# A change to a kernel

A Trainium2 kernel in raw Bass. Each change is traced through the code before it is run; then its result is given, and at the end why.

## The inputs

From the reference program:

~~~python
kernel_name = 'mk_prb_d1_jaxref_r8_e60e9e'
~~~

The reference program's inputs, by name, type and shape:

~~~text
L0_attn_x: float32 [4, 512, 256]
L0_attn_Wq: float32 [2048, 256]
L0_attn_Wk: float32 [2048, 256]
L0_attn_Wv: float32 [2048, 256]
L0_attn_Wa: float32 [2048, 256]
L0_attn_ba: float32 [2048]
L0_attn_Wb: float32 [16, 256]
L0_attn_bb: float32 [16]
L0_attn_conv_q_w: float32 [2048, 1, 4]
L0_attn_conv_q_b: float32 [2048]
L0_attn_conv_k_w: float32 [2048, 1, 4]
L0_attn_conv_k_b: float32 [2048]
L0_attn_conv_v_w: float32 [2048, 1, 4]
L0_attn_conv_v_b: float32 [2048]
L0_attn_Wg: float32 [2048, 256]
L0_attn_ln_g: float32 [128]
L0_attn_ln_b: float32 [128]
L0_attn_Wo: float32 [256, 2048]
L0_ffn_W_router: float32 [256, 8]
L0_ffn_W_gate: float32 [256, 688]
L0_ffn_W_up: float32 [256, 688]
L0_ffn_W_down: float32 [688, 256]
L0_ffn_sA_gate: float32 [256, 8]
L0_ffn_sB_gate: float32 [8, 688]
L0_ffn_sA_up: float32 [256, 8]
L0_ffn_sB_up: float32 [8, 688]
L0_ffn_sA_down: float32 [688, 8]
L0_ffn_sB_down: float32 [8, 256]
L0_ffn_A_gate: float32 [8, 256, 8]
L0_ffn_B_gate: float32 [8, 8, 688]
L0_ffn_A_up: float32 [8, 256, 8]
L0_ffn_B_up: float32 [8, 8, 688]
L0_ffn_A_down: float32 [8, 688, 8]
L0_ffn_B_down: float32 [8, 8, 256]
L0_ffn_expert_bias: float32 [8]
~~~

## The kernel

This version passes the check below. Parts that the changes do not touch are left out, as marked.

~~~python
from contextlib import ExitStack
import concourse.bass as bass
from concourse import mybir
F32 = mybir.dt.float32
ALU = mybir.AluOpType
ACT = mybir.ActivationFunctionType
AX = mybir.AxisListType
B, T, D, H, DH = 4, 512, 256, 16, 128
NP = B * H
NT = B * T
KC = 4
E, R, DFF = 8, 8, 688
C = 16
BL = 4
NB = C // BL
NSUP = T // C
HALO = (KC - 1) * B
NI = 2 * C
LR = E * R + R
NF = (DFF + 127) // 128
FW = (DFF + NF - 1) // NF
FT = [min(FW, DFF - FW * f) for f in range(NF)]
NX = NT // 128
CH = 512
NCH = NT // CH
OFF = [0, 7, 12, 15]
K_SCALE = float(DH) ** -0.5
HALF = NP // 2
PC = 256
NPC = NT // PC
PT_ = PC // B
PSC = PT_ // C
OSC = CH // B // C
# ... lines 34 to 40 left out
NSMALL = WR0 + 2 * E
PIECES = []
# ... lines 43 to 46 left out
NPIECE = [len(x) for x in PIECES]
NXP = 4
NWK = 2 * sum(NPIECE) + 2 * NXP
WK0 = [2 * sum(NPIECE[:m]) for m in range(NB)]
NR = 16
SLOTS = [list(range(0, 5)), list(range(5, 10)), list(range(10, 14)), list(range(14, 18))]
ADD_AT = [[(0, 0), (1, 0), (1, 1), (2, 1), (3, 2)], [(0, 1), (1, 1), (2, 0), (2, 1), (3, 2)],
          [(0, 1), (1, 1), (2, 1), (3, 2)], [(0, 1), (1, 1), (2, 1), (3, 2)]]
NQ = 3 * H // 4
JOBS, FIRST, EXTRA = [], [], []
# ... lines 57 to 59 left out
    more = [("b", 4 * x + 2 * i, 2) for i in range(2)] if x < NQ // 3 else [("a", 2 * (x - NQ // 3), 2)]
    EXTRA.append(range(len(JOBS), len(JOBS) + len(more)))
    JOBS += more
NJ = len(JOBS)
WSLOT = {"q": 0, "k": 1, "v": 2, "a": 3}
TAPS = KC - 1
def build(nc, x_tm, wqT, wkT, wvT, waT, wgT, woT, small, w_gate, w_up, w_down, a_gate, b_gate,
          a_up, b_up, a_down, b_down, out):
    def dram(name, shape):
        return nc.dram_tensor(name, shape, F32, kind="Internal").ap()
# ... lines 70 to 75 left out
    with ExitStack() as ctx:
        def sb(name, shape):
            return ctx.enter_context(nc.sbuf_tensor(name, shape, F32))
        def sem(name):
            return ctx.enter_context(nc.semaphore(name))
        XNT = sb("XNT", [128, 2, HALO + NT])
        SM = sb("SM", [128, NSMALL])
# ... lines 83 to 87 left out
        mask4 = sb("mask4", [128, 4])
        eps = sb("eps", [128, 1])
        NARENA = 48256
        arena = sb("arena", [128, NARENA])
        CW = SM[:, CW0:CW0 + 3 * KC * H].rearrange("p (x i h) -> p x i h", x=3, i=KC)
        CB = SM[:, CB0:CB0 + 3 * H].rearrange("p (x h) -> p x h", x=3)
        BA = SM[:, BA0:BA0 + H]
        BB = SM[:, BB0:BB0 + H]
        LNG, LNB = SM[:, LN0:LN0 + 1], SM[:, LN0 + 1:LN0 + 2]
        WB = SM[:, WB0:WB0 + 2 * H].rearrange("p (c h) -> p c h", c=2)
        EB = SM[:, EB0:EB0 + E]
        WR = SM[:, WR0:WR0 + 2 * E].rearrange("p (c e) -> p c e", c=2)
        pos = [0]
        def take(n):
            pos[0] += n
            assert pos[0] <= NARENA
            return arena[:, pos[0] - n:pos[0]]
        W4 = take(4 * 2 * H * DH).rearrange("p (x c n) -> p x c n", x=4, c=2)
        after_w4 = pos[0]
        KQST = take(PSC * NI * NP)
        KRST = take(PSC * C * NP)
        BVST = take(PSC * C * NP)
        AST = take(PSC * C * NP)
        BETA = take(PSC * C * NP)
        PRE = take(2 * 4 * (HALO + PC)).rearrange("p (s h n) -> p s h n", s=2, h=4)
        ACC = take(3 * 4 * PC).rearrange("p (s h n) -> p s h n", s=3, h=4)
        SIG = take(2 * 4 * PC).rearrange("p (s h n) -> p s h n", s=2, h=4)
        def by_head(tile, h, nh=1, te=1, e=0):
            v = tile.rearrange("p (t e g b h) -> p e g h t b", e=te, g=2, b=B, h=8)[:, e, h // 8]
            return v[:, h % 8:h % 8 + nh]
        pos[0] = 0
        S = take(NP * DH).rearrange("v (p k) -> v p k", p=NP)
        Sr = S.rearrange("v (u a r e) k -> v u r a e k", u=4, a=2, r=4)
        Xf = [take(NI * NP)]
        PTZ = take(4 * 8 * DH).rearrange("r (g s v) -> r g s v", g=4, s=8)
# ... lines 123 to 132 left out
        STR = take(2 * 4 * DH).rearrange("k (s a e v) -> k s a e v", s=2, a=2, e=2)
        Xf.append(take(NI * NP))
        KTBf.insert(0, take(2048))
        X = [x.rearrange("v (i p) -> v i p", p=NP) for x in Xf]
        KTB = [x.rearrange("r (s e k) -> r s e k", s=8, e=2) for x in KTBf]
        KQ = [x.rearrange("k (i p) -> k i p", p=NP) for x in KQf]
        KR = [x.rearrange("k (a t p) -> k a t p", a=2, p=HALF) for x in KRf]
        BV = [x.rearrange("v (t p) -> v t p", p=NP) for x in BVf]
        A = [x.rearrange("v (t p) -> v t p", p=NP) for x in Af]
        W = take(C * NP).rearrange("v (a t p) -> v a t p", a=2, p=HALF)
        PR = take(16 * NP).rearrange("k (i p) -> k i p", p=NP)
        GBD = take(2 * 24 * HALF).rearrange("r (a i p) -> r a i p", a=2, i=24)
        G2 = take(8 * NI * 8).rearrange("r (s i p) -> r s i p", s=8, p=8)
        PPf = take(C * NP)
        PP = PPf.rearrange("v (p t) -> v p t", t=C)
        WHT = PPf[:, 0:256]
        TT = PPf[:, 256:256 + 7 * NP].rearrange("v (a i p) -> v a i p", a=2, i=7)
        KP = take(C * NP).rearrange("k (p t) -> k p t", t=C)
        PTf = take(8 * DH)
        PT = PTf.rearrange("r (s v) -> r s v", s=8)
        OT = take(C * NP)
        SFX = [take(NB * 3 * NP).rearrange("v (m j p) -> v m j p", m=NB, j=3) for _ in range(2)]
        ABL = [take(NB * NP).rearrange("v (m p) -> v m p", m=NB) for _ in range(2)]
        ASF = [take(NB * NP).rearrange("v (m p) -> v m p", m=NB) for _ in range(2)]
        ACH = [take(NP) for _ in range(2)]
        WGT = take(2 * H * DH).rearrange("p (c n) -> p c n", c=2)
        wgt_at = pos[0] - 2 * H * DH
        pos[0] = 0
        WO = take(H * D).rearrange("p (h d) -> p h d", h=H)
        OC = take(OSC * C * NP)
        GATE = take(H * CH).rearrange("p (h n) -> p h n", h=H)
        BASEC = take(4 * D).rearrange("p (q d) -> p q d", q=4)
        SQO = take(2 * CH).rearrange("p (s n) -> p s n", s=2)
        STD = take(2 * CH).rearrange("p (s n) -> p s n", s=2)
        RSTD = take(2 * CH).rearrange("p (s n) -> p s n", s=2)
        NRM = take(2 * CH).rearrange("p (s n) -> p s n", s=2)
        AFF = take(2 * CH).rearrange("p (s n) -> p s n", s=2)
        Z = take(2 * CH).rearrange("p (s n) -> p s n", s=2)
        YT = take(2 * CH).rearrange("p (c n) -> p c n", c=2)
        centre = take(128)
        assert pos[0] <= wgt_at
        pos[0] = after_w4
        XIN = take(NX * D).rearrange("p (n d) -> p n d", n=NX)
        XNf = take(NX * D)
        XN = XNf.rearrange("p (n d) -> p n d", n=NX)
        GT = XNf[:, 0:NX * 64].rearrange("p (n a b) -> p n a b", n=NX, a=E)
        EQ = XNf[:, 1024:1024 + NX * 64].rearrange("p (n a b) -> p n a b", n=NX, a=E)
        WEXP = XNf[:, 2048:2048 + NX * LR].rearrange("p (n l) -> p n l", n=NX)
        HID = XNf[:, 0:NF * CH].rearrange("p (f t) -> p f t", f=NF)
        WG = take(2 * DFF).rearrange("p (c f) -> p c f", c=2)
        WU = take(2 * DFF).rearrange("p (c f) -> p c f", c=2)
        WD = take(NF * D).rearrange("p (f d) -> p f d", f=NF)
        BG = take(DFF)
        BU = take(DFF)
        AD = take(NF * LR).rearrange("p (f l) -> p f l", f=NF)
        AG = take(2 * LR).rearrange("p (c l) -> p c l", c=2)
        AU = take(2 * LR).rearrange("p (c l) -> p c l", c=2)
        BD = take(D)
        WT = take(NT)
        XAG = take(CH)
        XAU = take(CH)
        SG = take(2 * CH).rearrange("p (s t) -> p s t", s=2)
        SQ = SG.rearrange("p s t -> p (s t)")
        HAD = take(CH)
        BASE = take(2 * D).rearrange("p (s d) -> p s d", s=2)
        ST8 = take(8 * NX).rearrange("p (k n) -> p k n", k=8)
        SC = take(NX * E).rearrange("p (n e) -> p n e", n=NX)
        BI = take(NX * E).rearrange("p (n e) -> p n e", n=NX)
        RK = take(NX * E).rearrange("p (n e) -> p n e", n=NX)
        tri = take(E * E).rearrange("p (e f) -> p e f", e=E)
        PS = ctx.enter_context(nc.psum_tensor("PS", [128, 8 * 512], F32))
        def bank(i, n=512, k=1):
            return PS[:, 512 * i:512 * i + n * k]
# ... lines 206 to 214 left out
        had_psum, had_ready = sem("had_psum"), sem("had_ready")
        ffn_psum, base_ready = sem("ffn_psum"), sem("base_ready")
        base_stored = [sem(f"base_stored{i}") for i in range(2)]
        job_full, job_free = sem("job_full"), sem("job_free")
        tap_add, sig_ready, silu_done = sem("tap_add"), sem("sig_ready"), sem("silu_done")
        k_scaled, v_silu, kr_staged = sem("k_scaled"), sem("v_silu"), sem("kr_staged")
        kq_stored, kr_stored, bv_stored, a_stored = sem("kq_stored"), sem("kr_stored"), sem("bv_stored"), sem("a_stored")
        in_ready = [sem(f"in_ready{i}") for i in range(2)]
        zeros, sfx = sem("zeros"), sem("suffix_products")
        up_psum, s_updated, s_scaled = sem("up_psum"), sem("s_updated"), sem("s_scaled")
        st_psum, st_ready, ro_psum, x_ready = sem("st_psum"), sem("st_ready"), sem("ro_psum"), sem("x_ready")
        prod_ready, bcast_psum = sem("prod_ready"), sem("bcast_psum")
        wk_full, wk_free = sem("work_full"), sem("work_free")
        w_ready, x_decayed, wg_ready, x_step = sem("w_ready"), sem("x_decayed"), sem("wg_ready"), sem("x_step")
        what_ready, x_blk = sem("what_ready"), sem("x_block_decayed")
        wht_psum, wht_ready = sem("wht_psum"), sem("wht_ready")
        kp_ready, kt_psum, kt_ready = sem("kp_ready"), sem("kt_psum"), sem("kt_ready")
        p_ready, pt_psum, pt_ready, ptz_ready = sem("p_ready"), sem("pt_psum"), sem("pt_ready"), sem("ptz_ready")
        o_ready, o_stored = sem("o_ready"), sem("o_stored")
        ld_last, ld_wo, oc_in, centre_ready = sem("ld_last"), sem("ld_wo"), sem("oc_in"), sem("centre_ready")
        gate_psum, gate_raw, gate_ready, base_in = sem("gate_psum"), sem("gate_raw"), sem("gate_ready"), sem("base_in")
        cen_psum, squared, var_psum, std = sem("cen_psum"), sem("squared"), sem("var_psum"), sem("std")
        rstd, normed, affine, gated = sem("rstd"), sem("normed"), sem("affine"), sem("gated")
        y_step, y_ready, yt_psum, fin, out_stored = sem("y_step"), sem("y_ready"), sem("yt_psum"), sem("out_tile"), sem("out_stored")
        block = ctx.enter_context(nc.Block())
        x_v = x_tm.rearrange("(n p) d -> p n d", p=128)
        @block.sync
        def _(sp):
            for c in range(4):
                sp.dma_start(XIN[:, 4 * c:4 * c + 4, :], x_v[:, 4 * c:4 * c + 4, :]).then_inc(ld_x[c], 16)
            n_ffn = 0
            for dst, src in ((WG, w_gate.rearrange("(c p) f -> p c f", p=128)),
                             (WU, w_up.rearrange("(c p) f -> p c f", p=128)),
                             (AG, a_gate.rearrange("(c p) l -> p c l", p=128)),
                             (AU, a_up.rearrange("(c p) l -> p c l", p=128)),
                             (BG[0:LR, :], b_gate), (BU[0:LR, :], b_up), (BD[0:LR, :], b_down),
                             (WD[0:FW, 0:NF - 1, :], w_down[0:FW * (NF - 1), :].rearrange("(f p) d -> p f d", p=FW)),
                             (WD[0:FT[-1], NF - 1, :], w_down[FW * (NF - 1):DFF, :]),
                             (AD[0:FW, 0:NF - 1, :], a_down[0:FW * (NF - 1), :].rearrange("(f p) l -> p f l", p=FW)),
                             (AD[0:FT[-1], NF - 1, :], a_down[FW * (NF - 1):DFF, :])):
                sp.dma_start(dst, src).then_inc(ld_ffn, 16)
                n_ffn += 1
            assert n_ffn == 11
# ... lines 258 to 261 left out
            with sp.Fori(0, NCH) as c:
                for q in range(4):
                    sp.wait_ge(base_ready, c * 4 + q + 1)
                    sp.dma_start(base_d[bass.ds(c * CH + 128 * q, 128), :], BASE[:, q % 2, :]).then_inc(base_stored[q % 2], 16)
            def store_chunk(c, which):
                for dst, tile, staged, count, stored in (
                        (kq_d, KQST, silu_done, c * NQ + 2 * NQ // 3 + 3, kq_stored),
                        (kr_d, KRST, kr_staged, c * (NQ // 3) + NQ // 3, kr_stored),
                        (bv_d, BVST, silu_done, c * NQ + NQ + 3, bv_stored),
                        (a_d, AST, job_free, c * NJ + NJ + 8, a_stored))[which]:
                    sp.wait_ge(staged, count)
                    sp.dma_start(dst[bass.ds(c * PSC, PSC)].rearrange("s k x -> k s x"),
                                 tile.rearrange("k (s x) -> k s x", s=PSC)).then_inc(stored, 16)
# ... lines 275 to 277 left out
            def load(n, c):
                for dst, src in ((KQf, kq_d), (KRf, kr_d), (BVf, bv_d), (Af, a_d)):
                    s = src[n] if isinstance(n, int) else src[bass.ds(n, 1)].rearrange("s k x -> k (s x)")
                    sp.dma_start(dst[c], s).then_inc(in_ready[c], 16)
            def store_outputs(n):
                sp.wait_ge(o_ready, n + 2)
                sp.dma_start(o_d[bass.ds(n, 1)].rearrange("s v x -> v (s x)"), OT).then_inc(o_stored, 16)
# ... lines 285 to 310 left out
            sp.dma_start(OC.rearrange("v (s x) -> v s x", s=OSC), o_d[0:OSC].rearrange("s v x -> v s x")).then_inc(oc_in, 16)
            sp.dma_start(BASEC[:, :, :], base_d[0:CH, :].rearrange("(q p) d -> p q d", p=128)).then_inc(base_in, 16)
            with sp.Fori(0, NCH - 1) as c:
                sp.wait_ge(cen_psum, c * H + H)
                sp.dma_start(OC.rearrange("v (s x) -> v s x", s=OSC), o_d[bass.ds(c * OSC + OSC, OSC)].rearrange("s v x -> v s x")).then_inc(oc_in, 16)
                for q in range(4):
                    sp.wait_ge(fin, c * 4 + q + 2)
                    sp.dma_start(out[bass.ds(c * CH + 128 * q, 128), :], BASEC[:, q, :]).then_inc(out_stored, 16)
                sp.wait_ge(out_stored, c * 64 + 64)
                sp.dma_start(BASEC[:, :, :], base_d[bass.ds(c * CH + CH, CH), :].rearrange("(q p) d -> p q d", p=128)).then_inc(base_in, 16)
            for q in range(4):
                sp.wait_ge(fin, (NCH - 1) * 4 + q + 2)
                sp.dma_start(out[(NCH - 1) * CH + 128 * q:(NCH - 1) * CH + 128 * (q + 1), :], BASEC[:, q, :]).then_inc(out_stored, 16)
            sp.wait_ge(out_stored, NCH * 64)
        @block.gpsimd
        def _(pool):
# ... lines 327 to 329 left out
            nc.gpsimd.memset(ones[:, :], 1.0).then_inc(consts, 1)
            nc.gpsimd.memset(eps[:, :], 1e-5).then_inc(consts, 1)
            nc.gpsimd.memset(XNT[:, :, 0:HALO], 0.0).then_inc(consts, 1)
            pool.wait_ge(consts, 5)
# ... lines 334 to 340 left out
        def _(act):
            act.wait_ge(consts, 4)
            for c in range(4):
                act.wait_ge(ln_var, c + 1)
                nc.scalar.activation(ST8[:, 2, 4 * c:4 * c + 4], ST8[:, 1, 4 * c:4 * c + 4], ACT.Sqrt,
                                     bias=eps[:, 0:1], scale=1.0 / D).then_inc(ln_std, 1)
                if c > 0:
                    for k in range(2):
                        act.wait_ge(xnT_psum, 2 * (c - 1) + k + 1)
                        nc.scalar.copy(XNT[:, k, HALO + CH * (c - 1):HALO + CH * c], bank(2 * (c - 1) + k)).then_inc(xnT_ready, 1)
            for k in range(2):
                act.wait_ge(xnT_psum, 6 + k + 1)
                nc.scalar.copy(XNT[:, k, HALO + CH * 3:HALO + CH * 4], bank(6 + k)).then_inc(xnT_ready, 1)
            act.wait_ge(logits, 1)
            nc.scalar.activation(SC[:, :, :], bank(0, 128).rearrange("p (n e) -> p n e", n=NX), ACT.Sigmoid).then_inc(scores, 1)
            for i in range(4):
                act.wait_ge(wT_psum, i + 1)
                nc.scalar.copy(WT[0:LR, CH * i:CH * (i + 1)], bank(1 + i)[0:LR, :]).then_inc(wT_ready, 1)
            with act.Fori(0, NCH) as c:
                for f in range(NF):
# ... lines 361 to 368 left out
            with act.Fori(0, NPC) as c:
                def job(g):
# ... lines 371 to 373 left out
                    if kind in "ab":
# ... lines 375 to 378 left out
                        ins.then_inc(job_free, 1)
                    else:
                        x, h = 4 * "qkv".index(kind) + h0 // 4, h0 % 4
                        nc.scalar.copy(PRE[:, x % 2, h, :], bk[:, 0:HALO + PC])
                        w = "qkv".index(kind)
                        nc.scalar.activation(ACC[:, x % 3, h, :], bk[:, HALO:HALO + PC], ACT.Identity, bias=CB[:, w, h0:h0 + 1],
                                             scale=CW[:, w, KC - 1, h0:h0 + 1]).then_inc(job_free, 1)
                def sigmoid(x):
                    act.wait_ge(tap_add, (c * NQ + x + 1) * (4 * TAPS))
                    nc.scalar.activation(SIG[:, x % 2], ACC[:, x % 3], ACT.Sigmoid).then_inc(sig_ready, 1)
                def stage_keys(x):
                    act.wait_ge(k_scaled, c * (NQ // 3) + x - NQ // 3 + 1)
                    if x == NQ // 3:
                        act.wait_ge(kr_stored, c * 16 + 16)
                    for h in range(4):
                        hh = 4 * (x - NQ // 3) + h
                        ins = nc.scalar.copy(KRST.rearrange("k (s g t b h) -> k g h s t b", s=PSC, g=2, b=B, h=8)[:, hh // 8, hh % 8],
                                             ACC[:, x % 3, h, :].rearrange("k (s t b) -> k s t b", s=PSC, b=B))
                    ins.then_inc(kr_staged, 1)
# ... lines 398 to 418 left out
            with act.Fori(0, NSUP // 2) as i:
                for c in range(2):
# ... lines 421 to 437 left out
                    def decay(k):
                        if k < NR:
                            u, r = divmod(k, 4)
                            act.wait_ge(s_updated, n * NR + k + 1)
                            for a in range(2):
                                for e in range(2):
                                    p = 16 * u + 8 * a + 2 * r + e
                                    ins = nc.scalar.mul(S[:, p, :], S[:, p, :], ACH[c][:, p:p + 1])
                            ins.then_inc(s_scaled, 1)
# ... lines 447 to 449 left out
                    for m in range(NB):
# ... lines 451 to 456 left out
                        if m < 2:
                            act.wait_ge(kt_psum, n * 2 + m + 1)
                            for s in range(4):
                                for e in range(2):
                                    ins = nc.scalar.mul(KTB[c][:, 4 * m + s, e, :], bank(0)[:, DH * s:DH * (s + 1)], maskKT[:, e:e + 1])
                            ins.then_inc(kt_ready, 1)
                    for k in range(2):
                        act.wait_ge(pt_psum, n * 2 + k + 1)
                        nc.scalar.copy(PT[:, 4 * k:4 * k + 4, :], bank(7 * k).rearrange("r (s v) -> r s v", s=4)).then_inc(pt_ready, 1)
                    act.wait_ge(pt_ready, n * 2 + 2)
                    for k in range(2):
                        for g in range(4):
                            nc.scalar.mul(PTZ[:, g, 4 * k:4 * k + 4, :], PT[:, 4 * k:4 * k + 4, :], mask4[:, g:g + 1]).then_inc(ptz_ready, 1)
                    act.wait_ge(x_step, n * C + C)
                    act.wait_ge(o_stored, n * 16 + 16)
                    nc.scalar.copy(OT.rearrange("v (t p) -> v t p", p=NP), X[c].rearrange("v (t e) p -> v e t p", e=2)[:, 1]).then_inc(o_ready, 1)
            act.wait_ge(o_stored, 16 * NSUP + 16)
            for h in range(H):
                act.wait_ge(gate_psum, h + 1)
                nc.scalar.copy(GATE[:, h, :], bank(h % 4)).then_inc(gate_raw, 1)
            def gate_sigmoid(q, count):
                act.wait_ge(gate_raw, count)
                g = GATE[:, 4 * q:4 * q + 4, :]
                nc.scalar.activation(g, g, ACT.Sigmoid).then_inc(gate_ready, 1)
            def project_out(c, more):
                for h in range(H + 4 if more else H + 2):
                    if h < H:
                        act.wait_ge(cen_psum, c * H + h + 1)
                        nc.scalar.activation(SQO[:, h % 2, :], bank(h % 3), ACT.Square).then_inc(squared, 1)
                    if 0 <= h - 1 < H:
                        act.wait_ge(var_psum, c * H + h)
                        nc.scalar.activation(STD[:, (h - 1) % 2, :], bank(4 + (h - 1) % 2), ACT.Sqrt, bias=eps[:, 0:1], scale=1.0 / DH).then_inc(std, 1)
                    if 0 <= h - 2 < H:
                        act.wait_ge(normed, c * H + h - 1)
                        nc.scalar.activation(AFF[:, h % 2, :], NRM[:, h % 2, :], ACT.Identity, bias=LNB, scale=LNG).then_inc(affine, 1)
                    if more and 0 <= h - 4:
                        j = h - 4
                        act.wait_ge(gate_psum, (c + 1) * H + j + 1)
                        act.wait_ge(gated, c * H + j + 1)
                        nc.scalar.copy(GATE[:, j, :], bank(3)).then_inc(gate_raw, 1)
                        if h >= H + 2:
                            q = h - H - 2
                            gate_sigmoid(q, (c + 1) * H + 4 * q + 4)
                act.wait_ge(y_step, c * H + H)
                for dh in range(2):
                    nc.scalar.copy(YT[:, dh, :], bank(6 + dh)).then_inc(y_ready, 1)
                if more:
                    for q in range(2, 4):
                        gate_sigmoid(q, (c + 1) * H + 4 * q + 4)
            for q in range(4):
                gate_sigmoid(q, 4 * q + 4)
            with act.Fori(0, NCH - 1) as c:
                project_out(c, True)
            project_out(NCH - 1, False)
        @block.vector
        def _(dve):
            tt = nc.vector.tensor_tensor
            for c in range(4):
                cs = slice(4 * c, 4 * c + 4)
                dve.wait_ge(ld_x[c], 16)
                nc.vector.tensor_reduce(ST8[:, 0, cs], XIN[:, cs, :], AX.X, ALU.add).then_inc(ln_step, 1)
                dve.wait_ge(ln_step, 5 * c + 1)
                nc.vector.tensor_scalar(ST8[:, 3, cs], ST8[:, 0, cs], -1.0 / D, None, ALU.mult).then_inc(ln_step, 1)
                dve.wait_ge(ln_step, 5 * c + 2)
                tt(XN[:, cs, :], XIN[:, cs, :], ST8[:, 3, cs].unsqueeze(2).to_broadcast([128, 4, D]), ALU.add).then_inc(ln_step, 1)
                dve.wait_ge(ln_step, 5 * c + 3)
                tt(SQ.rearrange("p (n d) -> p n d", n=4), XN[:, cs, :], XN[:, cs, :], ALU.mult).then_inc(ln_step, 1)
                dve.wait_ge(ln_step, 5 * c + 4)
                nc.vector.tensor_reduce(ST8[:, 1, cs], SQ.rearrange("p (n d) -> p n d", n=4), AX.X, ALU.add).then_inc(ln_var, 1)
                dve.wait_ge(ln_std, c + 1)
                nc.vector.reciprocal(ST8[:, 4, cs], ST8[:, 2, cs]).then_inc(ln_step, 1)
                dve.wait_ge(ln_step, 5 * c + 5)
                tt(XN[:, cs, :], XN[:, cs, :], ST8[:, 4, cs].unsqueeze(2).to_broadcast([128, 4, D]), ALU.mult).then_inc(xn_ready, 1)
            dve.wait_ge(consts, 7)
            nc.vector.tensor_reduce(maskG[:, :], ident[:, :].rearrange("r (j p) -> r p j", p=HALF), AX.X, ALU.add).then_inc(masks, 1)
            nc.vector.tensor_reduce(mask8[:, :], ident[:, :].rearrange("r (p t) -> r p t", p=8), AX.X, ALU.add).then_inc(masks, 1)
            nc.vector.tensor_reduce(mask4[:, :], ident[:, :].rearrange("r (g x) -> r g x", g=4), AX.X, ALU.add).then_inc(masks, 1)
            nc.vector.tensor_reduce(maskKT[:, :], ident[:, :].rearrange("r (g e i) -> r e g i", g=4, e=2), AX.XY, ALU.add).then_inc(masks, 1)
            dve.wait_ge(ld_small, 16)
            dve.wait_ge(scores, 1)
            steps = [0]
            def link(ins):
                ins.then_inc(rt_step, 1)
                steps[0] += 1
                dve.wait_ge(rt_step, steps[0])
            link(tt(BI[:, :, :], SC[:, :, :], EB.unsqueeze(1).to_broadcast([128, NX, E]), ALU.add))
            other = BI.unsqueeze(2).to_broadcast([128, NX, E, E])
            own = BI.unsqueeze(3).to_broadcast([128, NX, E, E])
# ... lines 545 to 547 left out
            link(tt(EQ, EQ, tri[:, :, :].unsqueeze(1).to_broadcast([128, NX, E, E]), ALU.mult))
            link(tt(GT, GT, EQ, ALU.add))
            link(nc.vector.tensor_reduce(RK[:, :, :], GT, AX.X, ALU.add))
            link(nc.vector.tensor_scalar(RK[:, :, :], RK[:, :, :], 1.5, None, ALU.is_lt))
            link(tt(RK[:, :, :], RK[:, :, :], SC[:, :, :], ALU.mult))
            link(nc.vector.tensor_reduce(ST8[:, 5, :], RK[:, :, :], AX.X, ALU.add))
            link(nc.vector.tensor_scalar(ST8[:, 5, :], ST8[:, 5, :], 1e-8, None, ALU.add))
            link(nc.vector.reciprocal(ST8[:, 6, :], ST8[:, 5, :]))
            link(nc.vector.tensor_scalar(ST8[:, 6, :], ST8[:, 6, :], 1.0 / R, None, ALU.mult))
            link(tt(RK[:, :, :], RK[:, :, :], ST8[:, 6, :].unsqueeze(2).to_broadcast([128, NX, E]), ALU.mult))
            link(nc.vector.memset(WEXP[:, :, E * R:LR], 1.0 / R))
            link(nc.vector.tensor_copy(WEXP[:, :, 0:E * R].rearrange("p n (e r) -> p n e r", e=E),
                                       RK.unsqueeze(3).to_broadcast([128, NX, E, R])))
            assert steps[0] == 15
            dve.wait_ge(wT_ready, 4)
            nc.vector.nop().then_inc(had_ready, 1)
            with dve.Fori(0, NCH) as c:
                wt = WT[0:LR, bass.ds(c * CH, CH)]
                for k, dst in enumerate((XAG, XAU)):
                    dve.wait_ge(xa_psum, c * 2 + k + 1)
# ... lines 568 to 576 left out
                for q in range(4):
                    dve.wait_ge(ffn_psum, c * 4 + q + 1)
                    dve.wait_ge(base_stored[q % 2], c * 32 + 16 * (q // 2) + 16)
                    tt(BASE[:, q % 2, :], bank(6 + q % 2, D), XIN[:, bass.ds(c * 4 + q, 1), :].rearrange("p a d -> p (a d)"), ALU.add).then_inc(base_ready, 1)
            for _ in range(3):
                nc.vector.nop().then_inc(silu_done, 1)
            with dve.Fori(0, NPC) as c:
                def conv(x):
                    kind = JOBS[FIRST[x]][0]
                    w = "qkv".index(kind)
                    dve.wait_ge(job_free, c * NJ + 8 + FIRST[x] + 4)
                    for i in range(TAPS):
                        for h in range(4):
                            hh = 4 * (x % (NQ // 3)) + h
                            if i > 0:
                                dve.wait_ge(tap_add, (c * NQ + x) * (4 * TAPS) + 4 * (i - 1) + h + 1)
                            acc = ACC[:, x % 3, h, :]
                            nc.vector.scalar_tensor_tensor(acc, PRE[:, x % 2, h, B * i:B * i + PC], CW[:, w, i, hh:hh + 1], acc, ALU.mult, ALU.add).then_inc(tap_add, 1)
                def finish(x):
                    kind, h0, _ = JOBS[FIRST[x]]
# ... lines 597 to 603 left out
                    elif kind == "k":
                        nc.vector.scalar_tensor_tensor(acc, sig, K_SCALE, acc, ALU.mult, ALU.mult).then_inc(k_scaled, 1)
                        dve.wait_ge(k_scaled, c * (NQ // 3) + x - NQ // 3 + 1)
                        tt(by_head(KQST, h0, 4, 2, 0), acc_t, by_head(BETA, h0, 4), ALU.mult).then_inc(silu_done, 1)
# ... lines 608 to 618 left out
            def decays(base, c):
                A4 = Af[c].rearrange("v (m j p) -> v m j p", m=NB, j=BL)
                nc.vector.tensor_copy(SFX[c][:, :, 2, :], A4[:, :, 3, :]).then_inc(sfx, 1)
                tt(SFX[c][:, :, 1, :], A4[:, :, 2, :], A4[:, :, 3, :], ALU.mult).then_inc(sfx, 1)
                dve.wait_ge(sfx, base + 2)
# ... lines 624 to 626 left out
                dve.wait_ge(sfx, base + 4)
                nc.vector.tensor_copy(ASF[c][:, 2, :], ABL[c][:, 3, :]).then_inc(sfx, 1)
                tt(ASF[c][:, 1, :], ABL[c][:, 2, :], ABL[c][:, 3, :], ALU.mult).then_inc(sfx, 1)
                dve.wait_ge(sfx, base + 6)
# ... lines 631 to 633 left out
            def prods(m, j, c):
                t = BL * m + j
                e, hi = 2 * t + 1, 2 * BL * (m + 1)
                tt(PR[:, OFF[j]:OFF[j] + hi - e, :].rearrange("k i (a p) -> k a i p", a=2), KQ[c][:, e:hi, :].rearrange("k i (a p) -> k a i p", a=2),
                   KR[c][:, :, t, :].unsqueeze(2).to_broadcast([128, 2, hi - e, HALF]), ALU.mult).then_inc(prod_ready, 1)
            dve.wait_ge(job_full, NPC * NJ)
            for tile in (PTZ[:, :, :, :], KTBf[1], Xf[0]):
                nc.vector.memset(tile, 0.0).then_inc(zeros, 1)
            dve.wait_ge(bv_stored, 16 * NPC + 16)
            dve.wait_ge(a_stored, 16 * NPC + 16)
            dve.wait_ge(in_ready[0], 64)
            for c in range(2):
                nc.vector.memset(ASF[c][:, NB - 1, :], 1.0).then_inc(zeros, 1)
            dve.wait_ge(zeros, 6)
            decays(0, 0)
            for j in range(BL):
                prods(0, j, 0)
            with dve.Fori(0, NSUP // 2) as i:
                for c in range(2):
# ... lines 653 to 656 left out
                    def mask_piece(m, u):
                        if m < NB - 1:
                            half, a, b = PIECES[m][u]
                            k = WK0[m] + u
                            dve.wait_ge(wk_full, wk + k + 1)
                            tt(GBD[:, half, a - 8:b - 8, :], bank(3 + k % 2)[:, 0:HALF * (b - a)].rearrange("r (i p) -> r i p", p=HALF),
                               maskG[:, :].unsqueeze(1).to_broadcast([128, b - a, HALF]), ALU.mult).then_inc(wk_free, 1)
                        else:
                            k = WK0[m] + u
                            dve.wait_ge(wk_full, wk + k + 1)
                            tt(G2[:, 2 * u:2 * u + 2].rearrange("r s i p -> r (s i) p"), bank(3 + k % 2).rearrange("r (x p) -> r x p", p=8),
                               mask8[:, :].unsqueeze(1).to_broadcast([128, 2 * NI, 8]), ALU.mult).then_inc(wk_free, 1)
                    def add_updates(m, at):
                        for k, x in zip(SLOTS[m], ADD_AT[m]):
                            if x == at and k < NR:
                                u, r = divmod(k, 4)
                                dve.wait_ge(up_psum, n * NR + k + 1)
                                sv = Sr[:, u, r].rearrange("v a e k -> v a (e k)")
                                tt(sv, sv, bank(7).rearrange("v (a x) -> v a x", a=2), ALU.add).then_inc(s_updated, 1)
                    for m in range(NB):
                        hi = 2 * BL * (m + 1)
                        for j in range(BL):
# ... lines 679 to 683 left out
                            tt(Xc[:, e:hi, :], Xc[:, e:hi, :], A[c][:, t, :].unsqueeze(1).to_broadcast([128, hi - e, NP]), ALU.mult).then_inc(x_decayed, 1)
                            for u in range(NPIECE[m] if m < NB - 1 else NXP):
                                if (min(u + 1, BL - 1) if m > 0 else u) == j:
                                    mask_piece(m, u)
                            add_updates(m, (j, 0))
# ... lines 689 to 694 left out
                            if m < NB - 1:
                                prods(m + 1, j, c)
                            else:
                                if j == 0:
                                    dve.wait_ge(in_ready[d], (i + 1 + c) * 64)
# ... lines 700 to 702 left out
                            xs = Xc[:, e:hi, :].rearrange("v i (a p) -> v a i p", a=2)
                            tt(xs, xs, TT[:, :, 0:hi - e, :], ALU.add).then_inc(x_step, 1)
                            add_updates(m, (j, 1))
                        wl = W[:, :, BL * m:BL * m + 3, :]
                        tt(wl, wl, SFX[c][:, m, :, :].rearrange("v j (a p) -> v a j p", a=2), ALU.mult).then_inc(what_ready, 1)
                        if m < NB - 1:
# ... lines 709 to 711 left out
                            for u, (half, a, b) in enumerate(PIECES[m]):
                                k = WK0[m] + NPIECE[m] + u
                                dve.wait_ge(wk_full, wk + k + 1)
                                xs = Xc[:, a:b, HALF * half:HALF * (half + 1)]
                                tt(xs, xs, bank(3 + k % 2)[:, 0:HALF * (b - a)].rearrange("v (i p) -> v i p", p=HALF), ALU.add).then_inc(wk_free, 1)
                            dve.wait_ge(wk_free, wk + WK0[m + 1])
                    dve.wait_ge(what_ready, n * NB + NB)
                    for a in range(2):
                        ps = slice(HALF * a, HALF * (a + 1))
                        tt(PP[:, ps, :].rearrange("v p (m j) -> v m j p", j=BL), W[:, a, :, :].rearrange("v (m j) p -> v m j p", j=BL),
                           ASF[c][:, :, ps].unsqueeze(2).to_broadcast([128, NB, BL, HALF]), ALU.mult).then_inc(p_ready, 1)
                    decays(n * 8 + 8, d)
                    dve.wait_ge(x_ready, n * NR + NR)
                    for u in range(NXP):
                        k = WK0[NB - 1] + NXP + u
                        dve.wait_ge(wk_full, wk + k + 1)
                        xs = X[d][:, :, 16 * u:16 * u + 16].rearrange("v i (a p) -> v a i p", a=2)
                        tt(xs, xs, bank(3 + u).rearrange("v (a i p) -> v a i p", a=2, p=8), ALU.add).then_inc(wk_free, 1)
                    dve.wait_ge(wk_free, wk + NWK)
            nc.vector.nop().then_inc(fin, 1)
            dve.wait_ge(oc_in, 16)
            nc.vector.tensor_scalar(centre, ident[:, :], -1.0 / DH, None, ALU.add).then_inc(centre_ready, 1)
            with dve.Fori(0, NCH) as c:
                for h in range(H + 1):
                    if h < H:
                        dve.wait_ge(std, c * H + h + 1)
                        nc.vector.reciprocal(RSTD[:, h % 2, :], STD[:, h % 2, :]).then_inc(rstd, 1)
                        dve.wait_ge(rstd, c * H + h + 1)
                        tt(NRM[:, h % 2, :], bank(h % 3), RSTD[:, h % 2, :], ALU.mult).then_inc(normed, 1)
                    if h > 0:
                        j = h - 1
                        dve.wait_ge(affine, c * H + j + 1)
                        if j % 4 == 0:
                            dve.wait_ge(gate_ready, c * 4 + j // 4 + 1)
                        if j >= 2:
                            dve.wait_ge(y_step, c * H + j - 1)
                        tt(Z[:, j % 2, :], AFF[:, j % 2, :], GATE[:, j, :], ALU.mult).then_inc(gated, 1)
                dve.wait_ge(base_in, c * 16 + 16)
                for q in range(4):
                    dve.wait_ge(yt_psum, c * 4 + 2 * (q // 2) + 2)
                    tt(BASEC[:, q, :], bank(4 + q // 2)[:, D * (q % 2):D * (q % 2 + 1)], BASEC[:, q, :], ALU.add).then_inc(fin, 1)
        @block.tensor
        def _(pe):
            mm = nc.tensor.matmul
            pe.wait_ge(consts, 7)
            for c in range(4):
                pe.wait_ge(xn_ready, c + 1)
                for k in range(2):
                    for i in range(4):
                        ins = nc.tensor.transpose(bank(2 * c + k)[:, 128 * i:128 * (i + 1)], XN[:, 4 * c + i, 128 * k:128 * (k + 1)], ident[:, :])
                    ins.then_inc(xnT_psum, 1)
            pe.wait_ge(ld_small, 16)
            pe.wait_ge(xnT_ready, 8)
# ... lines 765 to 775 left out
            with pe.Fori(0, NCH) as c:
                xs = [XNT[:, k, bass.ds(c * CH + HALO, CH)] for k in range(2)]
                for j, a in enumerate((AG, AU)):
                    pe.wait_ge(had_ready, c + 1)
# ... lines 780 to 808 left out
            with pe.Fori(0, NPC) as c:
                for g, (kind, h0, nh) in enumerate(JOBS):
                    pe.wait_ge(job_free, c * NJ + g + 1)
                    cols = HALO + PC if kind in "qkv" else PC
                    for k in range(nh):
                        for kt in range(2):
                            if kind == "b":
                                w = WB[:, kt, h0 + k:h0 + k + 1].to_broadcast([128, 128])
                            else:
                                w = W4[:, WSLOT[kind], kt, DH * (h0 + k):DH * (h0 + k + 1)]
                            ins = mm(bank(g % 8)[:, cols * k:cols * (k + 1)], w,
                                     XNT[:, kt, bass.ds(c * PC + (HALO + PC - cols), cols)], start=(kt == 0), stop=(kt == 1))
                    ins.then_inc(job_full, 1)
            def broadcast_products(prod_count):
                pe.wait_ge(prod_ready, prod_count)
                for a in range(2):
                    mm(bank(1 + a).rearrange("v (i p) -> v i p", p=HALF), ones[:, :], PR[:, :, HALF * a:HALF * (a + 1)], start=True, stop=True).then_inc(bcast_psum, 1)
            def key_products(m, u, c):
                half, a, b = PIECES[m][u]
                k = WK0[m] + u
                mm(bank(3 + k % 2)[:, 0:HALF * (b - a)].rearrange("r (i p) -> r i p", p=HALF), KR[c][:, half, BL * m:BL * (m + 1), :].rearrange("k t p -> k (t p)"),
                   KQ[c][:, a:b, HALF * half:HALF * (half + 1)], start=True, stop=True).then_inc(wk_full, 1)
# ... lines 831 to 835 left out
            with pe.Fori(0, NSUP // 2) as i:
                for c in range(2):
# ... lines 838 to 840 left out
                    def update(k):
                        if k < NR:
                            u, r = divmod(k, 4)
                            if k > 0:
                                pe.wait_ge(s_updated, n * NR + k)
                            if u % 2 == 0:
                                pe.wait_ge(ptz_ready, n * 8 + 4 * (u // 2) + r + 1)
                            for a in range(2):
                                s = 2 * u + a
                                ins = mm(bank(7)[:, 256 * a:256 * (a + 1)], PTZ[:, r, s, :], KTB[d][:, s].rearrange("r e k -> r (e k)"), start=True, stop=True)
                            ins.then_inc(up_psum, 1)
                    def read(k):
# ... lines 853 to 868 left out
                        if 0 <= j < NR:
# ... lines 870 to 873 left out
                            for a in range(2):
                                for e in range(2):
                                    q = 2 * a + e
                                    ins = nc.tensor.transpose(bank(6)[:, DH * q:DH * (q + 1)], Sr[:, u, r, a, e, :], ident[:, :])
                            ins.then_inc(st_psum, 1)
                    def products(m, u):
                        k = WK0[m] + u
                        pe.wait_ge(wk_free, wk + k - 1)
                        if m < NB - 1:
                            key_products(m, u, c)
                        else:
                            for a in range(2):
                                s = 2 * u + a
                                ins = mm(bank(3 + k % 2)[:, 256 * a:256 * (a + 1)].rearrange("r (i p) -> r i p", p=8), KP[:, 8 * s:8 * s + 8, :].rearrange("k p t -> k (p t)"),
                                         KQ[d][:, :, 8 * s:8 * s + 8], start=True, stop=True)
                            ins.then_inc(wk_full, 1)
                    for m in range(NB):
                        np_ = NPIECE[m] if m < NB - 1 else NXP
                        for x, k in enumerate(SLOTS[m]):
                            update(k)
# ... lines 894 to 900 left out
                            read(k)
                            late = 1 if m > 0 else 0
                            if x >= late and 2 + x - late < np_:
                                products(m, 2 + x - late)
                        if m < NB - 1:
# ... lines 906 to 918 left out
                            for u in range(2):
                                products(m + 1, u)
                        else:
                            pe.wait_ge(wg_ready, n * C + C)
                            broadcast_products(n * C + C + BL)
# ... lines 924 to 944 left out
            pe.wait_ge(wk_free, NWK * NSUP)
            pe.wait_ge(pt_ready, 2 * NSUP)
            def gate(h, xs, b):
                for kt in range(2):
                    ins = mm(bank(b), WGT[:, kt, DH * h:DH * (h + 1)], xs[kt], start=(kt == 0), stop=(kt == 1))
                ins.then_inc(gate_psum, 1)
            def project_out(c, more):
                for h in range(H + 4 if more else H + 3):
                    if h < H:
                        if h == 0:
                            pe.wait_ge(gate_raw, c * H + H)
                            pe.wait_ge(oc_in, c * 16 + 16)
                        if h >= 3:
                            pe.wait_ge(normed, c * H + h - 2)
                        mm(bank(h % 3).rearrange("v (t b) -> v t b", b=B), centre,
                           OC.rearrange("v (t g b h) -> v g h t b", g=2, b=B, h=8)[:, h // 8, h % 8], start=True, stop=True).then_inc(cen_psum, 1)
                    j = h - 1
                    if 0 <= j < H:
                        if j == 0:
                            pe.wait_ge(fin, c * 4 + 1)
                        if j >= 2:
                            pe.wait_ge(std, c * H + j - 1)
                        pe.wait_ge(squared, c * H + j + 1)
                        mm(bank(4 + j % 2), ones[:, :], SQO[:, j % 2, :], start=True, stop=True).then_inc(var_psum, 1)
                    j = h - 3
                    if 0 <= j < H:
                        pe.wait_ge(gated, c * H + j + 1)
                        for dh in range(2):
                            ins = mm(bank(6 + dh), WO[:, j, 128 * dh:128 * (dh + 1)], Z[:, j % 2, :], start=(j == 0), stop=(j == H - 1))
                        ins.then_inc(y_step, 1)
                    j = h - 4
                    if more and j >= 0:
                        pe.wait_ge(gate_raw, (c + 1) * H + j)
                        gate(j, [XNT[:, kt, bass.ds(c * CH + HALO + CH, CH)] for kt in range(2)], 3)
                pe.wait_ge(y_ready, c * 2 + 2)
                for q in range(4):
                    for dh in range(2):
                        ins = nc.tensor.transpose(bank(4 + q // 2)[:, D * (q % 2) + 128 * dh:D * (q % 2) + 128 * (dh + 1)], YT[:, dh, 128 * q:128 * (q + 1)], ident[:, :])
                    ins.then_inc(yt_psum, 1)
            for h in range(H):
                if h >= 4:
                    pe.wait_ge(gate_raw, h - 3)
                gate(h, [XNT[:, kt, HALO:HALO + CH] for kt in range(2)], h % 4)
            pe.wait_ge(centre_ready, 1)
            pe.wait_ge(ld_wo, 16)
# ... lines 990 to 992 left out
def kernel(**inputs):
# ... lines 994 to 997 left out
    def attn(k):
        return a["L0_attn_" + k]
    def ffn(k):
        return a["L0_ffn_" + k]
    def per_head(v):
        return np.moveaxis(v.reshape(H, DH, -1), 0, -1).reshape(DH, -1)
    def two_tiles(v):
        return v.reshape(2, 128, -1).transpose(1, 0, 2).reshape(128, -1)
    def rows(v):
        return np.broadcast_to(v[None, :], (128, v.shape[0]))
    def lora_a(experts, shared):
        return np.concatenate([experts.transpose(1, 0, 2).reshape(shared.shape[0], -1), shared], axis=1)
    def lora_b(experts, shared):
        return np.concatenate([experts.reshape(-1, shared.shape[1]), shared], axis=0)
    small = np.concatenate(
        [per_head(attn(f"conv_{t}_w").reshape(H * DH, KC)) for t in "qkv"]
        + [per_head(attn(f"conv_{t}_b")) for t in "qkv"]
        + [per_head(attn("ba")), rows(attn("bb")), attn("ln_g")[:, None], attn("ln_b")[:, None],
# ... lines 1016 to 1027 left out
    args = [nc.dram_tensor(k, v.shape, mybir.dt.from_np(v.dtype), kind="ExternalInput").ap() for k, v in arrays.items()]
    args.append(nc.dram_tensor("out", (NT, D), F32, kind="ExternalOutput").ap())
# ... lines 1030 to 1034 left out
~~~

## The check

Each version is built for the chip and then run in the instruction-level simulator with its race detector on. The run must end, and the outputs must be finite and agree with the reference within bounds. A version can fail by a data race, a semaphore race, a deadlock, NaN or inf, wrong values, a read of memory that it has not written, or a refusal by the build. The simulator fills memory that was never written with NaN and refuses most reads of bytes that still belong to an earlier tile.

## Change 1, to the kernel above

~~~diff
--- before.py
+++ after.py
@@ -163,7 +163,6 @@
         GATE = take(H * CH).rearrange("p (h n) -> p h n", h=H)
         BASEC = take(4 * D).rearrange("p (q d) -> p q d", q=4)
         SQO = take(2 * CH).rearrange("p (s n) -> p s n", s=2)
-        STD = take(2 * CH).rearrange("p (s n) -> p s n", s=2)
         RSTD = take(2 * CH).rearrange("p (s n) -> p s n", s=2)
         NRM = take(2 * CH).rearrange("p (s n) -> p s n", s=2)
         AFF = take(2 * CH).rearrange("p (s n) -> p s n", s=2)
@@ -233,7 +232,7 @@
         o_ready, o_stored = sem("o_ready"), sem("o_stored")
         ld_last, ld_wo, oc_in, centre_ready = sem("ld_last"), sem("ld_wo"), sem("oc_in"), sem("centre_ready")
         gate_psum, gate_raw, gate_ready, base_in = sem("gate_psum"), sem("gate_raw"), sem("gate_ready"), sem("base_in")
-        cen_psum, squared, var_psum, std = sem("cen_psum"), sem("squared"), sem("var_psum"), sem("std")
+        cen_psum, squared, var_psum = sem("cen_psum"), sem("squared"), sem("var_psum")
         rstd, normed, affine, gated = sem("rstd"), sem("normed"), sem("affine"), sem("gated")
         y_step, y_ready, yt_psum, fin, out_stored = sem("y_step"), sem("y_ready"), sem("yt_psum"), sem("out_tile"), sem("out_stored")
         block = ctx.enter_context(nc.Block())
@@ -479,16 +478,16 @@
                 g = GATE[:, 4 * q:4 * q + 4, :]
                 nc.scalar.activation(g, g, ACT.Sigmoid).then_inc(gate_ready, 1)
             def project_out(c, more):
-                for h in range(H + 4 if more else H + 2):
+                for h in range(H + 4 if more else H + 1):
                     if h < H:
                         act.wait_ge(cen_psum, c * H + h + 1)
                         nc.scalar.activation(SQO[:, h % 2, :], bank(h % 3), ACT.Square).then_inc(squared, 1)
                     if 0 <= h - 1 < H:
-                        act.wait_ge(var_psum, c * H + h)
-                        nc.scalar.activation(STD[:, (h - 1) % 2, :], bank(4 + (h - 1) % 2), ACT.Sqrt, bias=eps[:, 0:1], scale=1.0 / DH).then_inc(std, 1)
-                    if 0 <= h - 2 < H:
-                        act.wait_ge(normed, c * H + h - 1)
-                        nc.scalar.activation(AFF[:, h % 2, :], NRM[:, h % 2, :], ACT.Identity, bias=LNB, scale=LNG).then_inc(affine, 1)
+                        j = h - 1
+                        act.wait_ge(var_psum, c * H + j + 1)
+                        if j >= 2:
+                            act.wait_ge(normed, c * H + j - 1)
+                        nc.scalar.activation(RSTD[:, j % 2, :], bank(4 + j % 2), ACT.Abs_reciprocal_sqrt, bias=eps[:, 0:1], scale=1.0 / DH).then_inc(rstd, 1)
                     if more and 0 <= h - 4:
                         j = h - 4
                         act.wait_ge(gate_psum, (c + 1) * H + j + 1)
@@ -732,14 +731,20 @@
             dve.wait_ge(oc_in, 16)
             nc.vector.tensor_scalar(centre, ident[:, :], -1.0 / DH, None, ALU.add).then_inc(centre_ready, 1)
             with dve.Fori(0, NCH) as c:
-                for h in range(H + 1):
+                for h in range(H + 2):
                     if h < H:
-                        dve.wait_ge(std, c * H + h + 1)
-                        nc.vector.reciprocal(RSTD[:, h % 2, :], STD[:, h % 2, :]).then_inc(rstd, 1)
                         dve.wait_ge(rstd, c * H + h + 1)
+                        if h >= 2:
+                            dve.wait_ge(affine, c * H + h - 1)
                         tt(NRM[:, h % 2, :], bank(h % 3), RSTD[:, h % 2, :], ALU.mult).then_inc(normed, 1)
-                    if h > 0:
+                    if 0 <= h - 1 < H:
                         j = h - 1
+                        dve.wait_ge(normed, c * H + j + 1)
+                        if j >= 2:
+                            dve.wait_ge(gated, c * H + j - 1)
+                        nc.vector.tensor_scalar(AFF[:, j % 2, :], NRM[:, j % 2, :], LNG, LNB, ALU.mult, ALU.add).then_inc(affine, 1)
+                    if 0 <= h - 2 < H:
+                        j = h - 2
                         dve.wait_ge(affine, c * H + j + 1)
                         if j % 4 == 0:
                             dve.wait_ge(gate_ready, c * 4 + j // 4 + 1)
@@ -963,7 +968,7 @@
                         if j == 0:
                             pe.wait_ge(fin, c * 4 + 1)
                         if j >= 2:
-                            pe.wait_ge(std, c * H + j - 1)
+                            pe.wait_ge(rstd, c * H + j - 1)
                         pe.wait_ge(squared, c * H + j + 1)
                         mm(bank(4 + j % 2), ones[:, :], SQO[:, j % 2, :], start=True, stop=True).then_inc(var_psum, 1)
                     j = h - 3
~~~

### Trace

1. The hunks, in order.
   - Hunk 1 removes `STD`, so `RSTD`, `NRM`, `AFF`, `Z`, `YT` and `centre` each move down 1024 floats in `arena`.
   - Hunk 2 removes semaphore `std`.
   - Hunk 3 (ScalarE): the trip count without `more` becomes H+1. `Sqrt` into `STD` becomes `Abs_reciprocal_sqrt` into `RSTD`, incrementing `rstd`, with a wait on `normed`. The affine activation goes.
   - Hunk 4 (VectorE): H+2 trips. The reciprocal goes. A `tensor_scalar` writes `AFF`, and waits on `affine`, `normed` and `gated` appear.
   - Hunk 5 (TensorE): the wait before the variance matmul uses `rstd`.

2. Layout. H=16, CH=512, OSC=8. `WO` 4096, `OC` 8192, `GATE` 8192, `BASEC` 1024 and `SQO` 1024 end at 22528. New ranges: `RSTD` 22528 to 23552, `NRM` to 24576, `AFF` to 25600, `Z` to 26624, `YT` to 27648, `centre` to 27776. The total shrinks, so `assert pos[0] <= wgt_at` still holds. The old holders of these ranges were `STD`, `RSTD`, `NRM`, `AFF`, `Z` and `YT`.

3. Do the moved buffers meet scan-phase data still in use? `RSTD` takes the bytes of old `STD`, written by the same engine at the same point of the chain. `NRM`, `AFF`, `Z` and `YT` are written only after the first centring matmul, whose wait is `oc_in`, preceded on PE by `wk_free >= NWK * NSUP` and `pt_ready`. Only `centre` moves to an early write: VectorE writes 27648 to 27776 after its final `wk_free` wait and `oc_in >= 16`. By then VectorE has passed `x_ready, n * NR + NR` and all its own `wk_full` waits. Which scan buffer lies there depends on left-out takes between `PTZ` and `STR`. `STR` or a neighbour is plausible. No printed access is left unordered, but the exact holder cannot be named.

4. Who fills each new operand? `RSTD` is written by the activation, and VectorE waits `rstd, c * H + h + 1` before the multiply. `NRM[j%2]` is followed by `dve.wait_ge(normed, c * H + j + 1)`, which closes the same-engine read-after-write that the Trainium skill's VectorE page warns of. `AFF` is followed by `affine, c * H + j + 1`. `LNG` and `LNB` are [128,1] fp32 slices of `SM`; VectorE already passed `ld_small, 16`. Two pointer scalars of one dtype are legal, and all operands start at partition 0.

5. Activation operands: input `bank(4 + j % 2)` in PSUM, output in SBUF, bias `eps`, scale 1/DH. The value is 1/sqrt(sum/128 + 1e-5), the same quantity as before, and its argument is positive. Is the function itself suspect? The Trainium skill's ScalarE page names `Rsqrt` and `Reciprocal` for accuracy trouble; it does not say anything of `Abs_reciprocal_sqrt`. The new name is a different enum member, so neither a refusal nor an error follows. It remains an uncertainty.

6. `RSTD` reuse. For j=0,1 no `normed` wait is made. For j=2, c=0: `normed >= 1`, so the multiply for head 0 has read `RSTD[0]`. For j=15: `normed >= 14`, so head 13 is done. Across chunks, j=0 of c=1 needs `var_psum >= 17`; PE issued that matmul after waiting `gated >= 16` in chunk 0, and each `gated` followed its `affine` and `normed`. This orders the old reads.

7. `NRM` and `AFF` reuse. h=2 waits `affine >= 1`: `NRM[0]` has been read by affine 0. h=15 waits `affine >= 14`, head 13. `AFF` at j=2 waits `gated >= 1`; at j=15, `gated >= 14`. At a chunk start, `rstd >= 17` carries `gated >= 16` through PE and ScalarE. `Z` keeps `y_step, c*H+j-1`.

8. PSUM banks. Centring at h=3 writes bank 0 after `normed >= 1`; `Square` of head 0 finished before the variance matmul that led to that multiply. Square(h) and the multiply(h) share a bank, but the multiply follows rstd(h), hence squared(h), so the engines do not collide. Variance at j=2 rewrites bank 4 after `rstd >= 1`, the activation that read it. The final transposes write banks 4 and 5 after `y_ready`, itself after all activations. The next variance matmul waits `fin, c*4+1`; for c=1 that is 5, the initial nop plus four adds, so VectorE has read banks 4 and 5.

9. `SQO` reuse: `Square` at h=2 overwrites `SQO[0]`. In trip h=1 ScalarE already waited `var_psum >= 1`. At h=15, trip 14 waited `var_psum >= 14`, the reader of head 13. Closed as before.

10. Could the reordering deadlock? Take c=0, `more` true, trip 8.
    - PE: centring 8 needs `normed >= 6`; variance 7 needs `rstd >= 6` and `squared >= 8`; then the projection of head 5 needs `gated >= 6`.
    - ScalarE trip 8: square 8, then rstd 7 with `var_psum >= 8` and `normed >= 6`, then `gate_psum >= 21` and `gated >= 5`.
    - VectorE trip 7: multiply 7 needs `rstd >= 8`; affine 6; gated 5 needs `y_step >= 4`, given in PE trip 6.

    PE issues variance 7 before it blocks on `gated >= 6`; ScalarE produces rstd 7 before it blocks on `gate_psum`. VectorE then delivers gated 5, PE goes on to gate 4, and ScalarE is released. No cycle forms.

11. The ends. At h=16 ScalarE emits rstd 15. VectorE trip 16 does affine 15 and gated 14; trip 17 does gated 15. PE at h=18 waits `gated >= 16`, which is met. With `more`, ScalarE trips 17 to 19 handle gates only. In trip 18, copy 14 waits `gated >= 15`; trip 19 waits 16. Without `more`, H+1 trips cover all 16 activations, then `y_step, c*H+H` follows. In the early trips, head 0 is gated in VectorE trip 2, which needs rstd 2 from ScalarE trip 3, and PE trip 3 issues centring 3 and variance 2 before waiting `gated >= 1`.

12. Semaphore counts. `rstd`, `normed`, `affine` and `gated` each gain 16 per chunk, from one engine each, matching the `c * H` thresholds. Each engine's instructions increment in order, so no count can be met by another source. `gate_ready, c*4+j//4+1` is still waited at j%4==0. No printed reader of `std` or `STD` remains.

13. Weighing. Every reuse distance is covered, and no count is short. The riskiest new access is the write of `centre` at its lower address, closed by `dve.wait_ge(oc_in, 16)` behind the `x_ready` and `wk_free` waits. Next is the activation function, of which nothing adverse is known. The forecast is a pass.

Verdict before the run: it passes the check (chance of passing: 84 in 100).

### Result

The version passed the check. It also gave the right result on a Trainium2 chip.

## Why change 1 passed

A near version failed with a data race:

~~~text
RaceCondition: Single-core race (core 0)
WRITE(arena) without proper synchronization with prior op READ(arena) which is DVE instruction #5840, but this WRITE is only synchronized with DVE instructions through #5838.
[cut]
~~~

From that version to this one:

~~~diff
--- before.py
+++ after.py
@@ -735,8 +735,12 @@
                     if h < H:
                         dve.wait_ge(rstd, c * H + h + 1)
+                        if h >= 2:
+                            dve.wait_ge(affine, c * H + h - 1)
                         tt(NRM[:, h % 2, :], bank(h % 3), RSTD[:, h % 2, :], ALU.mult).then_inc(normed, 1)
                     if 0 <= h - 1 < H:
                         j = h - 1
                         dve.wait_ge(normed, c * H + j + 1)
+                        if j >= 2:
+                            dve.wait_ge(gated, c * H + j - 1)
                         nc.vector.tensor_scalar(AFF[:, j % 2, :], NRM[:, j % 2, :], LNG, LNB, ALU.mult, ALU.add).then_inc(affine, 1)
                     if 0 <= h - 2 < H:
~~~

The change moves the affine step from ScalarE to VectorE, so `NRM` and `AFF` are now each read and rewritten by the same engine in two alternating slots. Head 2's multiply overwrites `NRM[0]`, which head 0's `tensor_scalar` reads. Head 2's `tensor_scalar` overwrites `AFF[0]`, which head 0's gating multiply reads.

The wait `dve.wait_ge(affine, c * H + h - 1)` closes the first reuse: `affine >= 1` at h=2 and 14 at h=15. The wait `dve.wait_ge(gated, c * H + j - 1)` closes the second with the same values. The first two heads of a later chunk are covered through PE's `gated` waits in the chunk before.

The near version lacks only these two waits. Its message reports a write to `arena` after a read by DVE #5840, synchronized with DVE only through #5838. Without the `affine` wait, the multiply of head 2 has only `normed` of head 0 behind it, and the `affine` read came later. The pair is likely that one, since it comes first in program order, but the message does not name it. The `AFF` pair is unordered there only at head 15: up to head 14, the multiply before each `tensor_scalar` waits for an `rstd` whose variance matmul PE issues after its own `gated` wait.

The deciding rule comes from the message: program order on VectorE does not order this write after the earlier read; here an added wait does.

The trace in hindsight. The forecast was right. Step 7 decided it: it counted both reuse distances and named the two thresholds whose absence the near version shows. Step 13 ranked the `centre` write as the riskiest access, while the run of the near version points to the `NRM` and `AFF` reuse. Step 3 rested on left-out allocations and a guess about `STR`. The pass settles the open doubts for this kernel: the moved `centre` raised no race, and `Abs_reciprocal_sqrt` was accepted and gave values within bounds, also on the chip. The trace named no second fault.

To carry over. When a stage moves onto the engine that already runs its neighbours, check each double-buffered tile for a wait or an explicit drain between the old slot's last read and its next write, even when both are on that one engine.
